# Scale scratch tiles of the activation quantiser moved into PSUM, and the delta matmul batches moved within the TensorE slot

A Trainium2 kernel in raw Bass, reviewed for correctness before it was run.

## The reference

~~~python
import numpy as np
import jax
import jax.numpy as jnp
def _softmax(x, axis=-1):
    return jax.nn.softmax(x, axis=axis)
def _gelu(x):
    return jax.nn.gelu(x, approximate=True)
def _silu(x):
    return jax.nn.silu(x)
def _sigmoid(x):
    return jax.nn.sigmoid(x)
def _layernorm(x, axis=-1, eps=1e-05):
    m = jnp.mean(x, axis=axis, keepdims=True)
    v = jnp.var(x, axis=axis, keepdims=True)
    return (x - m) / jnp.sqrt(v + eps)
def _scatter_add(tgt, idx, src, axis=0):
    return tgt.at[idx].add(src)
def _segment_sum(src, seg, n):
    return jax.ops.segment_sum(src, seg, n)
kernel_name = 'mk_cond_seq_d2_seqx_r2_607cf9'
def setup_inputs(seed: int=0):
    np.random.seed(seed)
    _w = jnp.asarray
    def _rec_inputs():
        import jax
        import jax.numpy as jnp
        _rk = jax.random.key(seed)
        x = -0.0003929 + 0.9999 * jax.random.normal(jax.random.fold_in(_rk, 1), (4, 1024, 512), jnp.float32)
        _lenS = 1024 - jax.random.randint(jax.random.fold_in(_rk, 7), (4,), 0, max(1, 1024 // 4) + 1, jnp.int32)
        _lenS2 = 1024 - jax.random.randint(jax.random.fold_in(_rk, 8), (4,), 0, max(1, 1024 // 4) + 1, jnp.int32)
        cond_256 = -0.0209273 + 1.04763 * jax.random.normal(jax.random.fold_in(_rk, 11), (4, 128), jnp.float32)
        return (x, cond_256)
    x, cond_256 = _rec_inputs()
    def _L0_cond_setup():
        import jax, jax.numpy as jnp
        import numpy as np
        EPS = 1e-06
        def act_quant(x):
            scale = 127.0 / jnp.clip(jnp.max(jnp.abs(x), axis=-1, keepdims=True), 1e-05, None)
            return jnp.clip(jnp.round(x * scale), -128.0, 127.0) / scale
        def weight_quant(w):
            scale = 1.0 / jnp.clip(jnp.mean(jnp.abs(w)), 1e-05, None)
            return jnp.clip(jnp.round(w * scale), -1.0, 1.0) / scale
        key = jax.random.key(seed)
        k0, k1, k2, k3, k4 = jax.random.split(key, 5)
        B, S, D, FF, C = (4, 2048, 512, 2048, 128)
        return {'x': jax.random.normal(k0, (B, S, D), jnp.float32), 'cond': jax.random.normal(k1, (B, C), jnp.float32), 'norm_w': jax.random.normal(k2, (D, C), jnp.float32) * 0.02, 'up_w': jax.random.normal(k3, (2 * FF, D), jnp.float32) * 0.02, 'down_w': jax.random.normal(k4, (D, FF), jnp.float32) * 0.02}
    _L0_cond_all = _L0_cond_setup()
    _L0_cond_in = {k: v for k, v in _L0_cond_all.items() if k in ('norm_w', 'up_w', 'down_w')}
    del _L0_cond_all
    def _L1_cond_setup():
        import jax, jax.numpy as jnp
        import numpy as np
        DIM = 512
        BN = 128
        H = 128
        DELTA_SCALE = 0.1
        key = jax.random.key(seed)
        ks = jax.random.split(key, 10)
        B, L = (16, 1024)
        def init(k, shape, fan_in):
            bound = 1.0 / np.sqrt(fan_in)
            return jax.random.uniform(k, shape, jnp.float32, -bound, bound)
        return {'x': jax.random.normal(ks[0], (B, L, DIM), jnp.float32), 'h_lang': jax.random.normal(ks[1], (B, H), jnp.float32), 'Wd': init(ks[2], (BN, DIM), DIM), 'bd': init(ks[3], (BN,), DIM), 'Wu': init(ks[4], (DIM, BN), BN), 'bu': init(ks[5], (DIM,), BN), 'Wdd': init(ks[6], (BN * DIM, H), H), 'bdd': init(ks[7], (BN * DIM,), H), 'Wdu': init(ks[8], (DIM * BN, H), H), 'bdu': init(ks[9], (DIM * BN,), H)}
    _L1_cond_all = _L1_cond_setup()
    _L1_cond_in = {k: v for k, v in _L1_cond_all.items() if k in ('Wd', 'bd', 'Wu', 'bu', 'Wdd', 'bdd', 'Wdu', 'bdu')}
    del _L1_cond_all
    return {'x': x, 'cond_256': cond_256, 'L0_cond_norm_w': _L0_cond_in['norm_w'], 'L0_cond_up_w': _L0_cond_in['up_w'], 'L0_cond_down_w': _L0_cond_in['down_w'], 'L1_cond_Wd': _L1_cond_in['Wd'], 'L1_cond_bd': _L1_cond_in['bd'], 'L1_cond_Wu': _L1_cond_in['Wu'], 'L1_cond_bu': _L1_cond_in['bu'], 'L1_cond_Wdd': _L1_cond_in['Wdd'], 'L1_cond_bdd': _L1_cond_in['bdd'], 'L1_cond_Wdu': _L1_cond_in['Wdu'], 'L1_cond_bdu': _L1_cond_in['bdu']}
def reference(x, cond_256, L0_cond_norm_w, L0_cond_up_w, L0_cond_down_w, L1_cond_Wd, L1_cond_bd, L1_cond_Wu, L1_cond_bu, L1_cond_Wdd, L1_cond_bdd, L1_cond_Wdu, L1_cond_bdu):
    import jax
    import jax.numpy as jnp
    def _L0_cond_ref(x, cond, norm_w, up_w, down_w):
        import jax, jax.numpy as jnp
        import numpy as np
        EPS = 1e-06
        def act_quant(x):
            scale = 127.0 / jnp.clip(jnp.max(jnp.abs(x), axis=-1, keepdims=True), 1e-05, None)
            return jnp.clip(jnp.round(x * scale), -128.0, 127.0) / scale
        def weight_quant(w):
            scale = 1.0 / jnp.clip(jnp.mean(jnp.abs(w)), 1e-05, None)
            return jnp.clip(jnp.round(w * scale), -1.0, 1.0) / scale
        scale = cond @ norm_w.T + 1.0
        ms = jnp.mean(x * x, axis=-1, keepdims=True)
        h = x * (scale[:, None, :] * jax.lax.rsqrt(ms + EPS))
        u = h @ up_w.T
        val, gate = jnp.split(u, 2, axis=-1)
        h = val * jax.nn.gelu(gate, approximate=False)
        hq = h + jax.lax.stop_gradient(act_quant(h) - h)
        wq = down_w + jax.lax.stop_gradient(weight_quant(down_w) - down_w)
        y = hq @ wq.T
        return y + x
    def _L1_cond_ref(x, h_lang, Wd, bd, Wu, bu, Wdd, bdd, Wdu, bdu):
        import jax, jax.numpy as jnp
        import numpy as np
        DIM = 512
        BN = 128
        H = 128
        DELTA_SCALE = 0.1
        B, L, D = x.shape
        dWd = ((h_lang @ Wdd.T + bdd) * DELTA_SCALE).reshape(B, BN, D)
        dWu = ((h_lang @ Wdu.T + bdu) * DELTA_SCALE).reshape(B, D, BN)
        Wd_b = Wd + dWd
        Wu_b = Wu + dWu
        down = jax.nn.relu(jnp.einsum('bld,bnd->bln', x, Wd_b) + bd)
        up = jnp.einsum('bln,bdn->bld', down, Wu_b) + bu
        return x + up
    x = _L0_cond_ref(x, cond_256, L0_cond_norm_w, L0_cond_up_w, L0_cond_down_w)
    x = _L1_cond_ref(x, cond_256, L1_cond_Wd, L1_cond_bd, L1_cond_Wu, L1_cond_bu, L1_cond_Wdd, L1_cond_bdd, L1_cond_Wdu, L1_cond_bdu)
    return x
_drawn_inputs = setup_inputs
def setup_inputs(seed=0):
    import zlib
    import numpy as np
    out = dict(_drawn_inputs(seed))
    spreads = {}
    factors = {'L1_cond_bd': 5.009}
    for name, (base, spread) in spreads.items():
        noise = np.random.default_rng([zlib.crc32(name.encode()), seed]).standard_normal(out[name].shape)
        drawn = base * np.exp(spread * noise) if base else spread * noise
        out[name] = jnp.asarray(drawn.astype(out[name].dtype))
    for name, factor in factors.items():
        out[name] = (out[name] * factor).astype(out[name].dtype)
    return out
~~~

## The kernel before

This version passed the check below.

Parts that the change does not touch are left out, as marked.

~~~python
from contextlib import ExitStack
import concourse.bass as bass
from concourse import mybir
F32 = mybir.dt.float32
F32R = mybir.dt.float32r
F16 = mybir.dt.float16
BF16 = mybir.dt.bfloat16
F8 = mybir.dt.float8e4
I32 = mybir.dt.int32
ALU = mybir.AluOpType
ACT = mybir.ActivationFunctionType
AX = mybir.AxisListType
P = 128
ROUND = 1.5 * 2.0 ** 23
DELTA_SCALE = 0.1
EPS = 1e-6
X_BITS = 9
EXPONENT = 0x7F800000
ONE_EXPONENT = 2.0 ** 23
W_BITS = 14
def conditioned_block(nc, x, cond, norm_w, up_w, down_w, Wd, bd, Wu, bu, Wdd, bdd, Wdu, bdu, out):
    NB, L, D = x.shape
    C = cond.shape[1]
    FF = down_w.shape[1]
    BN = Wd.shape[0]
    N = NB * L
    CH = 512
    NCH = N // CH
    TT = CH // P
    KD = D // P
    FT = FF // P
    HB = C // 32
    GROUPS = 12
    UNITS, HALVES, NATT = 96, 3, 4
    PARTS = 64
# ... lines 36 to 38 left out
    x1_dram = nc.dram_tensor("x1_scratch", (N, D), F32, kind="Internal").ap()
    delta_dram = nc.dram_tensor("delta_scratch", (GROUPS, P, 512), F32, kind="Internal").ap()
# ... lines 41 to 44 left out
    with ExitStack() as ctx:
        def sb(name, shape, dt):
            return ctx.enter_context(nc.sbuf_tensor(name, shape, dt))
        def sem(name):
            return ctx.enter_context(nc.semaphore(name))
# ... lines 50 to 54 left out
        q = qreg[:, :].bitcast(BF16).rearrange("p (f t) -> p f t", f=FT)
        x_split = sb("x_split", [P, 2, KD * CH], F32)
        x_halves = x_split[:, :, :].bitcast(F16).rearrange("p a (v k t) -> p a v k t", v=2, k=KD)
        xh = x_halves[:, :, 0]
        xl = x_halves[:, :, 1]
        xn = sb("xn", [P, TT, D], F32)
        xn_lo = xn[:, :, :].bitcast(F16)[:, :, 0:D]
        xn_hi = sb("xn_hi", [P, 2, D], F16)
        sc_row = sb("sc_row", [P, D], F32)
        xr = sb("xr", [P, 2, D], F32)
        bu_bc = sc_row
        g = sb("g", [P, 2, CH], F32)
        absrun = sb("absrun", [P, CH], F32)
        s_bc = sb("s_bc", [P, CH], F32)
        stage = sb("stage", [P, 512], F32)
        identf = sb("identf", [P, P], F32)
        identb = sb("identb", [P, P], BF16)
        ones = sb("ones", [P, P], F32)
        cond_rows = sb("cond_rows", [NB, C], F32)
        condT = sb("condT", [P, NB], F32)
        cond4 = sb("cond4", [P, HB, NB], F32)
        cond_diag = sb("cond_diag", [P, HB, 32], F32)
        sc = sb("sc", [P, KD, NB], F32)
        sc_now = sb("sc_now", [P, KD], F32)
        sc_abs = sb("sc_abs", [P, KD, NB], F32)
        absmax = sb("absmax", [P, 1], F32)
        allmax = sb("allmax", [P, 1], F32)
        max_diag = sb("max_diag", [1, 1], F32)
        max_row = sb("max_row", [1, 1], F32)
        pow2 = sb("pow2", [P, 1], F32)
        inv2 = sb("inv2", [P, 1], F32)
        desc = sb("desc", [P, 2 * FT], F32)
        wss = sb("wss", [P, 2 * FT], F32)
        wexp = sb("wexp", [P, 2 * FT], I32)
        winv = sb("winv", [P, 2 * FT], F32)
        ss = sb("ss", [P, TT], F32)
        rstd = sb("rstd", [P, TT], F32)
        mhalf = sb("mhalf", [P, TT], F32)
        m4 = sb("m4", [P, TT], F32)
        mc = sb("mc", [P, TT], F32)
        rs = sb("rs", [P, TT], F32)
        s4 = sb("s4", [P, TT], F32)
        fy = sb("fy", [P, TT], F32)
        wabs = sb("wabs", [P, 2 * TT], F32)
        unused = sb("unused_gelu", [P, 1], F32)
        wtot = sb("wtot", [P, 4], F32)
        bdc = sb("bdc", [P, 1], F32)
        with (nc.sbuf_tensor("delta_reg", [P, 19, 512], F32) as delta_reg,
              nc.sbuf_tensor("w_hi", [P, KD, 2 * FF], F16) as w_hi,
              nc.sbuf_tensor("w_lo", [P, KD, 2 * FF], F16) as w_lo):
            pass
        wd_lo = sb("wd_lo", [P, NB, D], F32R)
        wu_lo = sb("wu_lo", [P, KD, NB, BN], F32R)
        wd_first = sb("wd_first", [P, D], F32)
        wd_hi = sb("wd_hi", [P, NB - 1, D], F32R)
        wu_first = sb("wu_first", [P, D], F32)
        wu_hi = sb("wu_hi", [P, NB - 1, D], F32R)
        x1_hi = sb("x1_hi", [P, 2, KD, CH], F32R)
        out_own = sb("out_own", [P, 2, TT, D], F32)
        with nc.sbuf_tensor("x1T", [P, 2, KD, CH], F32) as x1T:
            pass
        x1_lo = sb("x1_lo", [P, 2, KD, CH], F32R)
        down_hi = sb("down_hi", [P, 2, CH], F32R)
        down_lo = sb("down_lo", [P, 2, CH], F32R)
        down_f32 = sb("down_f32", [P, 2, CH], F32)
        natT = delta_reg[:, 0:2 * NATT, :].rearrange("p (s k) (a m) -> p s k a m", k=2, a=HB)
        nat = delta_reg[:, 2 * NATT:2 * NATT + HALVES, :]
        part_w = delta_reg[:, 11:13, :].rearrange("p s (d h) -> p s d h", d=4)
        part_mul = delta_reg[:, 13:15, :].rearrange("p b (d h) -> p b d h", d=4)
        part_low = delta_reg[:, 15:17, :].rearrange("p s (b d h) -> p s b d h", b=NB, d=4)
        part_sum = delta_reg[:, 17:19, :].rearrange("p s e -> p (s e)").rearrange("p (b d) -> p b d", b=NB)
        cond_all = s_bc[:, :].rearrange("p (b h) -> p b h", b=NB)
        bank = [ctx.enter_context(nc.psum_tensor(f"bank{i}", [P, 512], F32)) for i in range(8)]
        GATE, VAL = [bank[0], bank[1]], [bank[2], bank[3]]
        Y, HY, TA, TB = bank[4:8]
        def upn(jj, i):
            o = (jj % 3) * 1024 + i * 512
            return qreg[:, o:o + 512]
        FIRST_SLOT, PAIRS = 11, 4
        def pieces(i):
            o = FIRST_SLOT + 2 * (i % PAIRS)
            return delta_reg[:, o:o + 2, :].rearrange("p s e -> p (s e)")
        pieces_q = xr[:, 0, :].bitcast(BF16)
        def down_rows(dt):
            o = (4, 8, 12, 8)[dt]
            return h[:, o:o + 4, :].rearrange("p a b -> p (a b)")
        base = [s_bc[:, :], xr[:, 0, :], qreg[:, 3072:3584], qreg[:, 3584:4096]]
        SPLIT = 3
        w_parts = delta_reg[:, 2 * NATT - 2:2 * NATT, :].rearrange("p s e -> p (s e)").bitcast(F16).rearrange("p (n v d) -> p n v d", n=2, v=2)
        def halves_done(jj, p):
            return 2 * jj + p + 1 if jj < SPLIT else SPLIT + jj + 1
        def w_bank(jj):
            return (VAL[1], GATE[1]) if jj == 1 else (Y, TB)
        def x_bank(k):
            return (GATE[1], TA, VAL[0], HY)[k]
        x1_buf = [xn[:, :, :], x_split[:, 0, :].rearrange("p (t d) -> p t d", t=TT), h[:, 8:12, :], h[:, 12:16, :]]
        out_buf = [out_own[:, 0, :, :], out_own[:, 1, :, :], h[:, 0:4, :], h[:, 4:8, :]]
        RING = 4
        delta_d = delta_reg[:, 0:4, :].rearrange("p s e -> p (s e)").rearrange("p (b d) -> p b d", b=NB)
        delta_u = delta_reg[:, 4:8, :].rearrange("p s e -> p (s e)").rearrange("p (k b n) -> p k b n", k=KD, b=NB)
        x1_bank = [GATE[0], VAL[0], GATE[1], VAL[1]]
        up_bank = [HY, TB, Y, TA]
        def first_bank(c, k):
            return (Y, HY)[k] if c == 1 and k < 2 else x1_bank[k]
        x1_order = (1, 2, 3, 0)
        cond_rep = xr[0:NB, 0, :]
        ident_ready, consts_ready = sem("ident_ready"), sem("consts_ready")
        small_in, base_in, cond_in = sem("small_in"), sem("base_in"), sem("cond_in")
        setup_pe, setup_act, setup_dve = (sem(n) for n in ("setup_pe", "setup_act", "setup_dve"))
        max_turned, max_found, max_spread = sem("max_turned"), sem("max_found"), sem("max_spread")
        desc_done, cond_spread, cond_turned, cond_copied, cond_ready, sc_copied = (sem(n) for n in ("desc_done", "cond_spread", "cond_turned", "cond_copied", "cond_ready", "sc_copied"))
        nat_in = [sem(f"nat_in{t}") for t in range(HALVES)]
        part_in = [sem(f"part_in{t}") for t in range(2)]
        cond_all_in, part_step, part_summed, layers_wide = sem("cond_all_in"), sem("part_step"), sem("part_summed"), sem("layers_wide")
# ... lines 169 to 184 left out
        gate_full, val_full, gelu_done, h_done, abs_done, max_done = (sem(n) for n in (
            "gate_full", "val_full", "gelu_done", "h_done", "abs_done", "max_done"))
        absrun_turned, max_read, scale_step, s_turned = (sem(n) for n in (
            "absrun_turned", "max_read", "scale_step", "s_turned"))
        h_scaled, q_done = sem("h_scaled"), sem("q_done")
        nat_turned, delta_mm, stage_full, stage_free = (sem(n) for n in (
# ... lines 191 to 205 left out
        TA_BASE = KD
        TA_SC = TA_BASE + 2
        TA_MEAN = TA_SC + 1
        TA_PIECE = TA_MEAN + 1
# ... lines 210 to 242 left out
        for n in range(FT - 3, FT * NCH):
            long_slot = n >= FT and 9 <= n % FT < 13
            for _ in range(1 + long_slot - (batch_end == n - 1)):
                if units < UNITS and batch_end != n:
                    unit_slots.setdefault(n, []).append(units)
                    units += 1
                    if units % NATT == 0:
                        batch_end = n
        def units_at(c, j):
            return unit_slots.get(FT * c + j, [])
        def batch_at(c, j):
            return [u // NATT for u in unit_slots.get(FT * c + j - 1, []) if u % NATT == NATT - 1]
        def batch_of(m):
# ... lines 256 to 262 left out
        def chunks(run):
            for c in range(NCH):
                run(c, c % 2, (c + 1) // 2 if c + 1 < NCH else None)
        @block.sync
        def _(sp):
# ... lines 268 to 356 left out
            def run(c, par, b):
                first, last = is_first(c), b is None
                for j in range(FT):
                    if first and j < FT - 4:
                        load_up(j + 4)
                    if first and j == 1:
                        load_rows(2)
                    if not last and j == (0 if first else 1):
                        load_x(c + 1)
                    if not last:
                        for t in lower_in(c, j):
                            turn_x_high(c + 1, t)
# ... lines 369 to 381 left out
                    if first and j == 11:
                        sp.wait_ge(ta_full, TA_BASE + 1)
                        sp.dma_start(s_bc[:, :], cond.rearrange("(a b) c -> a (b c)", a=1).to_broadcast([P, CH])).then_inc(cond_all_in, 16)
                        for v in range(HALVES):
                            load_nat(v)
                    for u in units_at(c, j):
                        for v in (2 * u + HALVES, 2 * u + HALVES + 1):
                            if v < 2 * UNITS:
# ... lines 390 to 392 left out
                    for i in parts_in(load_slots, FT * c + j):
                        load_part(i)
                    if not first:
                        if j in (7, 8):
                            load_xr(c - 1, j - 7)
                        if 10 <= j < 10 + TT:
                            store_x1(c - 1, j - 10)
                        if j in (11, 12):
                            load_xr(c - 1, j - 9)
                    for m in batch_at(c, j):
                        if m % 2 == 1:
                            store_stage(m)
# ... lines 405 to 454 left out
        def _(pool):
# ... lines 456 to 484 left out
            def run(c, par, b):
                if is_first(c):
                    norm_x(1)
                    pool.wait_ge(cond_all_in, 16)
                normed = is_first(c) or b is None
                for i in range(PARTS):
                    slot = sum_slots[max(i - 2, 0)]
                    if slot // FT == c:
                        if not normed and slot % FT >= 6:
                            norm_x(c + 1)
                            normed = True
# ... lines 496 to 514 left out
        def _(act):
# ... lines 516 to 570 left out
            def bias_pieces(i):
                if i == 0:
                    act.wait_ge(mean_step, 3)
                act.wait_ge(piece_in[i % PAIRS], 16 * (i // PAIRS + 1))
                act.activation(pieces(i), pieces(i), ACT.Copy, scale=wtot[:, 2:3], bias=ROUND).then_inc(piece_biased, 1)
            def read_sums(m):
                act.wait_ge(delta_mm, m + 2)
                act.wait_ge(stage_free, 16 * (m // 2 + 1))
                act.activation(stage[:, :], HY[:, :], ACT.Copy).then_inc(stage_full, 1)
            def run(c, par, b):
                first, last = is_first(c), b is None
                for j in range(FT):
                    n = FT * c + j
                    act.wait_ge(gate_full, n + 1)
                    if first:
                        act.wait_ge(desc_done, max(1, j))
                    if not (first and j < 2):
                        act.wait_ge(h_done, n - 1)
                    act.activation(g[:, j % 2, :], GATE[j % 2][:, :], ACT.Gelu,
# ... lines 590 to 594 left out
                    if first and 0 < j < FT - 3:
                        w_square(j + 3)
                    if not first and j < 8:
                        round_pair(c - 1, 2 * j)
                    if j < FT - 1:
# ... lines 600 to 606 left out
                    if first and j < 8:
# ... lines 608 to 610 left out
                        act.activation(half, half, ACT.Abs, accum_out=wabs[:, m:m + 1]).then_inc(rows_summed, 1)
                    if not last:
                        for t in squares_in(c, j):
                            square_x(c + 1, 1 - par, t)
# ... lines 615 to 618 left out
                    for i in pairs_turned(c, j):
                        copy_pieces(i)
                    for m in batch_at(c, j):
                        if m % 2 == 1:
                            read_sums(m)
# ... lines 624 to 687 left out
        def _(dve):
# ... lines 689 to 699 left out
            def w_scale(jj, halves=range(2)):
                for i in (1 - p for p in (halves if jj < SPLIT else (0,))):
                    m = 2 * jj + i
                    dve.tensor_scalar(upn(jj, i), upn(jj, i), winv[:, m:m + 1], None, ALU.mult).then_inc(w_scaled, 1)
            def scale_descales(a, b):
                dve.tensor_scalar(desc[:, a:b], desc[:, a:b], pow2[:, 0:1], 2.0 ** -X_BITS, ALU.mult, ALU.mult).then_inc(desc_done, 1)
            def w_lo_half(jj, halves=range(2)):
                if jj >= SPLIT:
                    dve.wait_ge(value_high, jj - SPLIT + 1)
                    dve.scalar_tensor_tensor(w_parts[:, jj % 2, 1, :], upn(jj, 0), winv[:, 2 * jj:2 * jj + 1], w_parts[:, jj % 2, 0, :],
                                             ALU.mult, ALU.subtract).then_inc(value_low, 1)
                    halves = (0,)
                for p in halves:
                    i = 1 - p
                    ft = jj + FT * i
                    cols = slice(ft * P, (ft + 1) * P)
                    dve.wait_ge(w_hi_done, halves_done(jj, p))
                    dve.tensor_tensor(w_lo[:, :, cols], w_bank(jj)[i][:, :].rearrange("p (k f) -> p k f", k=KD),
                                      w_hi[:, :, cols], ALU.subtract).then_inc(w_lo_done, 1)
            def mean_square(n):
                dve.wait_ge(x_squared, TT * (n + 1) - 1)
                dve.tensor_scalar(ss[:, :], ss[:, :], 1.0 / D, EPS, ALU.mult, ALU.add).then_inc(ms_done, 1)
            def x_lo_first(k):
                if k == 0:
                    dve.wait_ge(sc_copied, 1)
                dve.wait_ge(x_hi_done, k + 1)
                dve.scalar_tensor_tensor(xl[:, 0, k, :], x_bank(k)[:, :], sc_now[:, k:k + 1], xh[:, 0, k, :],
                                         ALU.mult, ALU.subtract).then_inc(ta_freed, 1)
            def scale_x(n, t, b):
                if t == 0:
                    dve.wait_ge(x_rstd, n + 2)
                    dve.wait_ge(ta_freed, ta_row(b) + 1)
                dve.scalar_tensor_tensor(xn[:, t, :], xn[:, t, :], rstd[:, t:t + 1], sc_row[:, :],
                                         ALU.mult, ALU.mult).then_inc(x_scaled, 1)
            def x_lower(n, t):
                dve.wait_ge(x_hi_done, KD + TT * (n - 1) + t + 1)
                dve.tensor_tensor(xn_lo[:, t, :], xn[:, t, :], xn_hi[:, t % 2, :], ALU.subtract).then_inc(x_lo_done, 1)
            def finish_max(c):
                dve.wait_ge(absrun_turned, c + 1)
                dve.tensor_reduce(m4[:, :], TB[:, :].rearrange("p (t f) -> p t f", t=TT), AX.X, ALU.max).then_inc(max_read, 1)
                dve.wait_ge(max_read, c + 1)
                dve.tensor_scalar(mc[:, :], m4[:, :], 1e-5, None, ALU.max).then_inc(scale_step, 1)
                dve.wait_ge(scale_step, 4 * c + 1)
                dve.reciprocal(rs[:, :], mc[:, :]).then_inc(scale_step, 1)
                dve.wait_ge(scale_step, 4 * c + 2)
                dve.tensor_scalar(s4[:, :], rs[:, :], 127.0, None, ALU.mult).then_inc(scale_step, 1)
                dve.tensor_scalar(fy[:, :], mc[:, :], wtot[:, 3:4], None, ALU.mult).then_inc(scale_step, 1)
            def quantise(c, k0):
                if k0 == 0:
                    dve.wait_ge(s_turned, c + 1)
                for k in (k0, k0 + 1):
                    dve.tensor_tensor(h[:, k, :], h[:, k, :], TB[:, :], ALU.mult).then_inc(h_scaled, 1)
            def quant_pieces(i):
                dve.wait_ge(piece_biased, i + 1)
                dve.tensor_scalar(pieces(i), pieces(i), ROUND + 1.0, ROUND - 1.0, ALU.min, ALU.max).then_inc(piece_quant, 1)
                if i > 0:
                    dve.wait_ge(ta_full, TA_PIECE + i)
                dve.wait_ge(piece_quant, 2 * i + 1)
                dve.tensor_scalar(pieces_q, pieces(i), ROUND, None, ALU.subtract).then_inc(piece_quant, 1)
            def turn_nat(u):
                t = u % NATT
                if u >= NATT:
                    dve.wait_ge(delta_mm, (u - NATT) // 4 + 2)
                for k in range(2):
                    v = 2 * u + k
                    dve.wait_ge(nat_in[v % HALVES], 16 * (v // HALVES + 1))
                    dve.transpose(natT[:, t, k, :, :].rearrange("p a (r e) -> p e a r", e=4),
                                  nat[:, v % HALVES, :]).then_inc(nat_turned, 1)
            def absolute_max(c, j):
                n = FT * c + j
                dve.wait_ge(abs_done, n + 1)
                if j == 0:
                    dve.tensor_copy(absrun[:, :], abs_tile(c, 0)).then_inc(max_done, 1)
                else:
                    dve.wait_ge(max_done, n)
                    dve.tensor_tensor(absrun[:, :], abs_tile(c, j), absrun[:, :], ALU.max).then_inc(max_done, 1)
            def sum_part(i):
                dve.wait_ge(part_step, 8 * i + 8)
                dve.tensor_reduce(part_sum[:, :, 4 * i:4 * i + 4], part_low[:, i % 2, :, :, :], AX.X, ALU.add).then_inc(part_summed, 1)
            def halves_of(ap, y):
                return ap.rearrange("p (a y d) -> p a y d", a=2, y=2)[:, :, y, :]
            def up_weights(b, w, base_w):
                dve.wait_ge(part_summed, PARTS)
                dve.scalar_tensor_tensor(halves_of(w, 1), part_sum[:, b, :].rearrange("p (a d) -> p a d", a=2), DELTA_SCALE,
                                         halves_of(base_w, 1), ALU.mult, ALU.add).then_inc(layers_wide, 1)
                dve.scalar_tensor_tensor(halves_of(w, 0), halves_of(TB[:, :], 0), DELTA_SCALE,
                                         halves_of(base_w, 0), ALU.mult, ALU.add).then_inc(layers_ready, 1)
            def layer_of_batch(b):
# ... lines 788 to 795 left out
                for i, (turned, base_w, hi, lo) in enumerate((
                        (HY[:, :], base_wd[:, :], wd_hi[:, b - 1, :], wd_lo[:, b, :]),
                        (TB[:, :], base_wu[:, :], wu_hi[:, b - 1, :], wu_lo[:, :, b, :]))):
                    dve.wait_ge(delta_turned, 2 * b + i + 1)
                    if b + i > 1:
# ... lines 801 to 822 left out
            def residual(c, t, bank):
# ... lines 824 to 827 left out
                else:
                    dve.wait_ge(xr_in[t % 2], 16 * (2 * c + t // 2 + 1))
                dve.wait_ge(scale_step, 4 * c + 4)
                dve.scalar_tensor_tensor(rows, bank[:, :], fy[:, t:t + 1], rows,
                                         ALU.mult, ALU.add).then_inc(y_done, 1)
            def turn_units(c, j):
                for u in units_at(c, j):
                    turn_nat(u)
            def run(c, par, b):
                first, last = is_first(c), b is None
                for j in range(FT):
                    n = FT * c + j
                    if not first and j == 0:
                        finish_max(c - 1)
                        if c == 1:
                            turn_units(0, FT - 1)
                        turn_units(c, j)
                    if not first and j < 8:
                        quantise(c - 1, 2 * j)
                    if j > 0:
                        absolute_max(c, j - 1)
                    if not first and 10 <= j < 10 + TT:
                        residual(c - 1, j - 10, Y)
                    if j > 0 and not first:
                        turn_units(c, j)
                    for i in parts_in(sum_slots, n):
# ... lines 854 to 856 left out
                    if first and j == 8:
                        dve.wait_ge(rows_summed, 2 * TT)
                        dve.reduce_sum(wtot[:, 0:1], wabs[:, :], AX.X).then_inc(mean_step, 1)
                    if first and 1 <= j < FT - 2:
                        w_lo_half(j + 2)
# ... lines 862 to 869 left out
                    if first:
                        dve.wait_ge(desc_done, max(1, j))
                    else:
                        dve.wait_ge(q_done, FT * (c - 1) + j + 1)
                    dve.scalar_tensor_tensor(h[:, j, :], VAL[j % 2][:, :], desc[:, 2 * j:2 * j + 1], g[:, j % 2, :],
                                             ALU.mult, ALU.mult).then_inc(h_done, 1)
                    if first and j == 8:
                        dve.wait_ge(ta_full, TA_MEAN + 1)
                        dve.tensor_scalar(wtot[:, 1:2], TA[:, 0:1], 1.0 / (D * FF), 1e-5, ALU.mult,
                                          ALU.max).then_inc(ta_freed, 1)
                        dve.wait_ge(ta_freed, TA_MEAN + 1)
                        dve.reciprocal(wtot[:, 2:3], wtot[:, 1:2]).then_inc(mean_step, 1)
                        dve.tensor_scalar(wtot[:, 3:4], wtot[:, 1:2], 1.0 / 127.0, None, ALU.mult).then_inc(mean_step, 1)
                    if first and j == 0:
                        w_lo_half(2)
# ... lines 885 to 896 left out
                    if first and j < FT - 1:
                        turn_units(c, j)
                    if not last:
                        if j == mean_slot(c):
                            mean_square(c + 1)
# ... lines 902 to 922 left out
            dve.wait_ge(setup_pe, 2)
            dve.tensor_scalar(sc[:, :, :], GATE[1][:, 0:KD * NB].rearrange("p (k b) -> p k b", k=KD), 1.0, None,
                              ALU.add).then_inc(setup_dve, 1)
            dve.wait_ge(setup_dve, 1)
            dve.scalar_tensor_tensor(sc_abs[:, :, :], sc[:, :, :], -1.0, sc[:, :, :], ALU.mult, ALU.max).then_inc(setup_dve, 1)
            dve.wait_ge(setup_dve, 2)
            dve.tensor_reduce(absmax[:, 0:1], sc_abs[:, :, :].rearrange("p k b -> p (k b)"), AX.X, ALU.max).then_inc(setup_dve, 1)
            dve.wait_ge(x_squared, 3)
            dve.wait_ge(x2_squared, 1)
            dve.tensor_scalar(ss[:, 2:4], ss[:, 2:4], 1.0 / D, EPS, ALU.mult, ALU.add).then_inc(ms_done, 1)
            dve.wait_ge(x_rstd, 1)
            for t in range(2):
                dve.tensor_scalar(xn[:, t, :], xn[:, t, :], rstd[:, t:t + 1], None, ALU.mult).then_inc(x_scaled, 1)
            dve.wait_ge(max_turned, 1)
            dve.tensor_reduce(max_row[:, :], VAL[1][0:1, 0:P], AX.X, ALU.max).then_inc(max_found, 1)
            dve.wait_ge(max_found, 1)
            dve.tensor_scalar(max_diag[:, :], identf[0:1, 0:1], max_row[:, 0:1], None, ALU.mult).then_inc(max_found, 1)
            dve.wait_ge(x_rstd, 2)
            dve.tensor_scalar(xn[:, 3, :], xn[:, 3, :], rstd[:, 3:4], None, ALU.mult).then_inc(x_scaled, 1)
            w_exponents(0)
            w_scale(0, (0,))
            dve.wait_ge(max_spread, 1)
            dve.tensor_scalar(allmax[:, :], VAL[1][:, P:P + 1], 2.0 ** -100, 2.0 ** 126, ALU.max, ALU.min).then_inc(setup_dve, 1)
            dve.wait_ge(setup_dve, 4)
            dve.tensor_scalar(pow2[:, :].bitcast(I32), allmax[:, :].bitcast(I32), EXPONENT, None, ALU.bitwise_and).then_inc(setup_dve, 1)
            dve.wait_ge(setup_dve, 5)
            dve.tensor_scalar(inv2[:, :].bitcast(I32), pow2[:, :].bitcast(I32), -1.0, 254.0 * ONE_EXPONENT, ALU.mult, ALU.add).then_inc(setup_dve, 1)
# ... lines 950 to 971 left out
            def quantise_last(k0):
                c = NCH - 1
                for k in (k0, k0 + 1):
                    dve.tensor_tensor(h[:, k, :], h[:, k, :], TB[:, :], ALU.mult).then_inc(h_scaled, 1)
                dve.wait_ge(h_scaled, FT * c + k0 + 1)
                dve.tensor_scalar(q[:, k0, :], h[:, k0, :], ROUND, ROUND, ALU.add, ALU.subtract).then_inc(q_done, 1)
# ... lines 978 to 992 left out
        def _(pe):
# ... lines 994 to 1028 left out
            def first_products():
# ... lines 1030 to 1069 left out
                turn_w(2)
            def delta_products(m):
                pe.wait_ge(nat_turned, 8 * m + 8)
                if m % 2 == 0:
# ... lines 1074 to 1090 left out
            def turn_delta_up(b):
                if b > 0:
                    pe.wait_ge(layers_ready, 2 * b)
                for k in range(0, KD, 2):
                    mm = pe.transpose(TB[:, k * P:(k + 1) * P], delta_u[:, k, b, :], identf[:, :])
                mm.then_inc(delta_turned, 1)
            def turn_absrun(c):
# ... lines 1098 to 1102 left out
                for t in range(TT):
                    mm = pe.transpose(TB[:, t * P:(t + 1) * P], absrun[:, t * P:(t + 1) * P], identf[:, :])
                mm.then_inc(absrun_turned, 1)
            def spread_scales(c):
                pe.wait_ge(scale_step, 4 * c + 3)
                for t in range(TT):
                    mm = pe.transpose(TB[:, t * P:(t + 1) * P], s4[:, t:t + 1].to_broadcast([P, P]), identf[:, :])
                mm.then_inc(s_turned, 1)
            def down_products(c, t):
                if t == 0:
                    pe.wait_ge(ta_freed, TA0)
                    pe.wait_ge(q_done, FT * (c + 1))
                if t > 0:
                    pe.wait_ge(y_done, TT * c + t)
                for f in range(FT):
                    mm = pe.matmul(Y[:, :], q[:, f, t * P:(t + 1) * P], wqT[:, f, :], start=(f == 0), stop=(f == FT - 1))
                mm.then_inc(y_full, 1)
            def last_down_products():
                for f in range(FT):
                    if f % 2 == 0:
                        pe.wait_ge(q_done, FT * (NCH - 1) + f // 2 + 1)
                    else:
                        pe.wait_ge(q_done_act, f // 2 + 1)
                    for t in range(TT):
                        mm = pe.matmul(x1_bank[t][:, :], q[:, f, t * P:(t + 1) * P], wqT[:, f, :], start=(f == 0), stop=(f == FT - 1))
                        if f == FT - 1:
                            mm.then_inc(y_full, 1)
            def run(c, par, b):
                first, last = is_first(c), b is None
                if not first:
                    for i in range(2):
                        pe.wait_ge(x_hi_turned[i], 32 * c)
                    pe.wait_ge(x_turned, 16 * TT * c)
                    pe.wait_ge(h_done, FT * c - 1)
                for j in range(FT):
                    n = FT * c + j
                    if first and j == 0:
                        first_products()
                        continue
                    if first:
                        pe.wait_ge(w_lo_done, halves_done(j, 0))
                    for m in batch_at(c, j):
                        delta_products(m)
                    if not (first and j < 2):
                        pe.wait_ge(gelu_done, n - 1)
                    up_products(par, FT + j, GATE[j % 2], gate_full)
                    if not first and j == 0:
                        turn_absrun(c - 1)
                    if last and 10 <= j < 14:
                        turn_delta_down(j - 10)
                    if first and j in (2, 3):
                        if j == 2:
                            pe.wait_ge(base_done, 2)
                        pe.wait_ge(ta_freed, TA_BASE + j - 2)
                        for k in range(KD):
                            mm = pe.transpose(TA[:, k * P:(k + 1) * P], base[2 * (j - 2)][:, k * P:(k + 1) * P], identf[:, :])
                        mm.then_inc(ta_full, 1)
                    if first and j + 2 < FT:
                        turn_w(j + 2)
                    if not (first and j < 2):
                        pe.wait_ge(max_done, n - 1)
                    if first:
                        if j < SPLIT:
                            pe.wait_ge(w_lo_done, halves_done(j, 1))
                        else:
                            pe.wait_ge(value_turned[j % 2], 32 * ((j - SPLIT) // 2 + 1))
                    up_products(par, j, VAL[j % 2], val_full)
                    if first and j == 8:
                        pe.wait_ge(mean_step, 1)
                        pe.wait_ge(ta_freed, TA_MEAN)
                        pe.matmul(TA[:, 0:1], ones[:, :], wtot[:, 0:1], start=True, stop=True).then_inc(ta_full, 1)
                    if last and 10 <= j < 14:
                        turn_delta_up(j - 10)
                    if not first and j == 0:
                        spread_scales(c - 1)
                    if row_in(c, j):
                        spread_row(b)
                    for i in pairs_turned(c, j):
                        turn_pieces(i)
                    if not first and 9 <= j < 9 + TT:
                        down_products(c - 1, j - 9)
            def keep_busy(count, bank=Y):
                for _ in range(count):
                    pe.matmul(bank[:, 0:P], identb[:, :], identb[:, :], start=True, stop=True)
            pe.wait_ge(ident_ready, 4)
            keep_busy(8)
            pe.wait_ge(cond_in, 16)
            pe.wait_ge(cond_spread, 1)
            pe.transpose(VAL[0][:, 0:NB], cond_rows[:, :], identf[0:NB, 0:NB]).then_inc(delta_mm, 1)
            for a in range(HB):
                mm = pe.transpose(VAL[0][:, NB * (a + 1):NB * (a + 2)], cond_rep[:, a * P:(a + 1) * P], identf[0:NB, 0:NB])
            mm.then_inc(cond_turned, 1)
            keep_busy(4)
            pe.wait_ge(small_in, 16)
            for k in range(KD):
                mm = pe.transpose(GATE[0][:, k * P:(k + 1) * P], g[:, 0, k * P:(k + 1) * P], identf[:, :])
            mm.then_inc(setup_pe, 1)
            keep_busy(6)
            pe.wait_ge(setup_act, 1)
            pe.wait_ge(cond_copied, 2)
            for k in range(KD):
                mm = pe.matmul(GATE[1][:, k * NB:(k + 1) * NB], g[:, 1, k * P:(k + 1) * P], condT[:, :], start=True, stop=True)
            mm.then_inc(setup_pe, 1)
            keep_busy(9)
            pe.wait_ge(setup_dve, 3)
            pe.wait_ge(consts_ready, 3)
            pe.matmul(VAL[1][0:1, 0:P], absmax[:, :], identf[:, :], start=True, stop=True).then_inc(max_turned, 1)
            keep_busy(4)
            for t in range(2):
                pe.wait_ge(x_scaled, t + 1)
                for k in range(KD):
                    pe.transpose(x_bank(k)[:, t * P:(t + 1) * P], xn[:, t, k * P:(k + 1) * P], identf[:, :])
            pe.wait_ge(max_found, 2)
            pe.matmul(VAL[1][:, P:P + 1], ones[0:1, :], max_diag[:, :], start=True, stop=True).then_inc(max_spread, 1)
# ... lines 1217 to 1241 left out
            def down_layer_first(c, bank, slices=range(KD)):
                pe.wait_ge(layers_ready, 2)
                for k in slices:
                    pe.wait_ge(x1T_done, KD * c + max(k + 1, 2 * c))
                    mm = pe.matmul(bank[:, :], wd_first[:, k * BN:(k + 1) * BN], x1T[:, c, k, :], start=(k == 0), stop=(k == KD - 1))
                    if k == KD - 1:
# ... lines 1248 to 1322 left out
INPUTS = ["x", "cond_256", "L0_cond_norm_w", "L0_cond_up_w", "L0_cond_down_w", "L1_cond_Wd", "L1_cond_bd", "L1_cond_Wu",
          "L1_cond_bu", "L1_cond_Wdd", "L1_cond_bdd", "L1_cond_Wdu", "L1_cond_bdu"]
def kernel(**inputs):
# ... lines 1326 to 1330 left out
    for name in INPUTS:
        a = np.ascontiguousarray(inputs[name])
        arrays[f"in_{name}"] = a
        args.append(nc.dram_tensor(f"in_{name}", a.shape, mybir.dt.from_np(a.dtype), kind="ExternalInput").ap())
    out = nc.dram_tensor("out_y", arrays["in_x"].shape, F32, kind="ExternalOutput").ap()
# ... lines 1336 to 1339 left out
~~~

## The change

The per-chunk maximum-to-scale chain in `finish_max` keeps its three small intermediates `m4`, `mc` and `rs` in the first twelve columns of PSUM bank `Y`, which is idle when a chunk starts, instead of in SBUF tiles. `s4` and `fy` stay in SBUF because a transpose and a per-partition scalar read them later. On TensorE the delta batches no longer stand ahead of the gate products. They run after the gate products when VectorE turns new units in the same slot, and otherwise after the value products, so the critical products start sooner.

~~~diff
--- before.py
+++ after.py
@@ -89,11 +89,8 @@
         winv = sb("winv", [P, 2 * FT], F32)
         ss = sb("ss", [P, TT], F32)
         rstd = sb("rstd", [P, TT], F32)
         mhalf = sb("mhalf", [P, TT], F32)
-        m4 = sb("m4", [P, TT], F32)
-        mc = sb("mc", [P, TT], F32)
-        rs = sb("rs", [P, TT], F32)
         s4 = sb("s4", [P, TT], F32)
         fy = sb("fy", [P, TT], F32)
         wabs = sb("wabs", [P, 2 * TT], F32)
         unused = sb("unused_gelu", [P, 1], F32)
@@ -126,8 +123,9 @@
         cond_all = s_bc[:, :].rearrange("p (b h) -> p b h", b=NB)
         bank = [ctx.enter_context(nc.psum_tensor(f"bank{i}", [P, 512], F32)) for i in range(8)]
         GATE, VAL = [bank[0], bank[1]], [bank[2], bank[3]]
         Y, HY, TA, TB = bank[4:8]
+        m4, mc, rs = (Y[:, TT * i:TT * (i + 1)] for i in range(3))
         def upn(jj, i):
             o = (jj % 3) * 1024 + i * 512
             return qreg[:, o:o + 512]
         FIRST_SLOT, PAIRS = 11, 4
@@ -735,16 +733,16 @@
                 dve.wait_ge(x_hi_done, KD + TT * (n - 1) + t + 1)
                 dve.tensor_tensor(xn_lo[:, t, :], xn[:, t, :], xn_hi[:, t % 2, :], ALU.subtract).then_inc(x_lo_done, 1)
             def finish_max(c):
                 dve.wait_ge(absrun_turned, c + 1)
-                dve.tensor_reduce(m4[:, :], TB[:, :].rearrange("p (t f) -> p t f", t=TT), AX.X, ALU.max).then_inc(max_read, 1)
+                dve.tensor_reduce(m4, TB[:, :].rearrange("p (t f) -> p t f", t=TT), AX.X, ALU.max).then_inc(max_read, 1)
                 dve.wait_ge(max_read, c + 1)
-                dve.tensor_scalar(mc[:, :], m4[:, :], 1e-5, None, ALU.max).then_inc(scale_step, 1)
+                dve.tensor_scalar(mc, m4, 1e-5, None, ALU.max).then_inc(scale_step, 1)
                 dve.wait_ge(scale_step, 4 * c + 1)
-                dve.reciprocal(rs[:, :], mc[:, :]).then_inc(scale_step, 1)
+                dve.reciprocal(rs, mc).then_inc(scale_step, 1)
                 dve.wait_ge(scale_step, 4 * c + 2)
-                dve.tensor_scalar(s4[:, :], rs[:, :], 127.0, None, ALU.mult).then_inc(scale_step, 1)
-                dve.tensor_scalar(fy[:, :], mc[:, :], wtot[:, 3:4], None, ALU.mult).then_inc(scale_step, 1)
+                dve.tensor_scalar(s4[:, :], rs, 127.0, None, ALU.mult).then_inc(scale_step, 1)
+                dve.tensor_scalar(fy[:, :], mc, wtot[:, 3:4], None, ALU.mult).then_inc(scale_step, 1)
             def quantise(c, k0):
                 if k0 == 0:
                     dve.wait_ge(s_turned, c + 1)
                 for k in (k0, k0 + 1):
@@ -1140,15 +1138,16 @@
                         first_products()
                         continue
                     if first:
                         pe.wait_ge(w_lo_done, halves_done(j, 0))
-                    for m in batch_at(c, j):
-                        delta_products(m)
                     if not (first and j < 2):
                         pe.wait_ge(gelu_done, n - 1)
                     up_products(par, FT + j, GATE[j % 2], gate_full)
                     if not first and j == 0:
                         turn_absrun(c - 1)
+                    if units_at(c, j):
+                        for m in batch_at(c, j):
+                            delta_products(m)
                     if last and 10 <= j < 14:
                         turn_delta_down(j - 10)
                     if first and j in (2, 3):
                         if j == 2:
@@ -1174,8 +1173,11 @@
                     if last and 10 <= j < 14:
                         turn_delta_up(j - 10)
                     if not first and j == 0:
                         spread_scales(c - 1)
+                    if not units_at(c, j):
+                        for m in batch_at(c, j):
+                            delta_products(m)
                     if row_in(c, j):
                         spread_row(b)
                     for i in pairs_turned(c, j):
                         turn_pieces(i)
~~~

## The check

The check is the build for the chip, then a run in the instruction-level simulator with its race detector on. The run must end, and the outputs must be finite and agree with the reference within bounds. The ways it can end:

A. it passes
B. a data race: two accesses to the same memory (SBUF, PSUM or DRAM) that nothing orders, a PSUM bank conflict among them
C. a semaphore race: a wait that different increments can meet, or an increment or clear that is not ordered with a wait and can change what the wait sees
D. deadlock or hang: instructions wait on each other for ever, whether the build finds the cycle, the simulator stops, or the run times out
E. NaN or inf turns up in an output or on the way
F. wrong values: finite, but they differ from the reference by more than the check allows
G. a read of memory that was never written or still holds another tile's data, or an access out of bounds
H. the build refuses the kernel: no space, an operand or instruction that the hardware rules do not allow, or a check of the builder such as low-precision accumulation
I. the chip stops the program with an error

## The review, before the run

**Operands.** `Y[:, TT*i:TT*(i+1)]` gives three disjoint fp32 column ranges, 0–3, 4–7 and 8–11. Each VectorE op in `finish_max` has one PSUM tensor input at most. The scalar `wtot[:, 3:4]` is in SBUF. Four-byte writes to PSUM are legal under the Trainium skill's page "PSUM — Partial Sum Buffer". `s4` stays in SBUF, where TensorE can read it. Safe.

**Chain inside `finish_max`.** `max_read` orders `m4` before `mc`. `scale_step` 4c+1 orders `mc` before `rs`, and 4c+2 orders `rs` before `s4`. `fy` reads `mc`, already complete at 4c+1. Counts are unchanged at four per chunk.

**Y in chunk 0.** `w_bank` uses Y only for value halves with `jj < SPLIT`, so `jj` 0 and 2. Their consumers finish early in chunk 0. The first `finish_max` runs in chunk 1 at j = 0.

**Y in chunks 1 to 7.**
- `down_products(c-1, t)` writes Y at j = 9..12, and `residual(..., Y)` reads it at j = 10..13.
- The next `finish_max` follows on the same VectorE queue, after those reads.
- The next Y matmul waits for `q_done` of all 16 tiles. Those need `h_scaled`, which VectorE raises after `fy`.
- The first matmul of each group has `start=True`, so the scratch values cannot be accumulated.

This is safe if in-order completion on VectorE counts as ordering. The old Y reuse appears to need the same.

**Delta batches.** Units start at slot 13. Batch 0 ends at slot 16, batch 1 at 21, batch 2 at 25, and the last (u95) at 109, so the last products run at slot 110, chunk 6, j = 14.
- A slot holding both a finished batch and new units is a long one, such as 26, 43 or 59. There `turn_nat` waits on `delta_mm`, and TensorE issues the batch after the gate products. Those need only `gelu_done >= n-1`, so there is no cycle.
- In the other slots VectorE has no unit to turn. The value products need only `max_done >= n-1`, produced in VectorE's slot n-1 or earlier.
- At j = 0, `spread_scales` needs `finish_max`, which needs only `turn_absrun`, already issued.
- `read_sums` in the same ACT slot waits for products that need only earlier ACT work.
- The two conditions are complementary, so every batch is issued once, in order. Once the batches start, HY has no other user until `turn_delta_down` in chunk 7.

**Least trusted: Y after the last chunk.** `finish_max(NCH-1)` must also run, in code not shown, and no `q_done`-guarded `down_products` follows it on Y. The last down products go to `x1_bank`, which is GATE and VAL. Y is then given to the second layer: `first_bank` returns `(Y, HY)[k]` for chunk 1, k < 2, and `up_bank` includes Y. `keep_busy` also defaults to Y, columns 0–127, exactly over the scratch.

The buffers suggest chunks 0 and 1 are filler for this gap. `x1_buf[0]` and `x1_buf[1]` are `xn` and `x_split[:, 0]`, free before the last quantisation, while chunks 2 and 3 need `h`. `down_layer_first` takes a partial `slices`, which fits work split around `last_down_products`. Chunk 1's use of Y and HY also fits, since GATE and VAL must be free for those products.

If the Y transposes come after `turn_absrun` and before `spread_scales`, they race with all of `m4`, `mc` and `rs`. If they come just after it, TensorE has waited only for `scale_step >= 4*c + 3`. The `fy` read of `mc` is increment 4c+4, so that read is still unordered. If they precede `turn_absrun`, the `m4` write can meet another engine's copy of Y into `x1T`. Each is a data race on the bank, and the old SBUF tiles could not meet it. The diff adds no wait for 4c+4 and changes nothing in the tail. It is safe only if hidden code orders every other use of Y either before the last `finish_max` starts or after the last scales are read.

**Numerics.** Same fp32 operations and constants.

Chances: A 38%, B 50%, C 1%, D 4%, E 1%, F 3%, G 1%, H 2%, I 0%.

Forecast: B

## The result

The version failed with a data race.

~~~text
PsumBankConflict: PSUM bank conflict (core 0): DVE WRITE(bank4) and the earlier Activation READ(bank4) both use PSUM bank 4, partitions 0-31, and nothing orders them: the earlier instruction is Activation instruction #657 and engine DVE is only synchronized with Activation instructions through #652. Two engines may not access one 2048-byte PSUM bank within the same 32-partition quadrant at the same time, reads included and whether or not their bytes overlap (here partitions 0-127 on Activation and 0-127 on DVE): the bank is one single-ported RAM per partition and the hardware does not arbitrate. On trn2 the NEFF runs to completion and NRT reports TRAINIUM_NC_ERROR_TYPE_PSUM_COLLISION (NRT_EXEC_COMPLETED_WITH_ERR, code 1004), a colliding read can return corrupted data and a colliding Activation or DVE write is mostly dropped; measured for every pairing of a PE write, an Activation read or write and a DVE read or write in one block, clean across quadrants and across banks. Order the two with a semaphore wait, or put them on different banks. (neuron-cc's scheduler fences such pairs, in a pass concourse does not run; Tile serializes the accesses to each PSUM bank.)
Prior Instruction I-3661 : ACT Activation wait:S[x1_turned]>=5 out=[dt.float32@x1T_set+2048:[[4096, 128], [1, 512]]] in=[dt.float32@bank4_set:[[512, 128], [1, 512]], 0, 1, 0] func=ActivationFunctionType.Copy  update:S[x1T_done]++1
Current Instruction I-6041 : DVE TensorReduce wait:S[absrun_turned]>=8 out=[dt.float32@bank4_set:[[512, 128], [1, 4]]] in=[dt.float32@bank7_set:[[512, 128], [128, 4], [1, 128]]] op=AluOpType.max axis=AxisListType.X  update:S[max_read]++1
Prior Instruction Traceback:
  File
~~~

## The repair

A later version passed the same check. Against the failing version:

~~~diff
--- before.py
+++ after.py
@@ -84,18 +84,19 @@
         pow2 = sb("pow2", [P, 1], F32)
         inv2 = sb("inv2", [P, 1], F32)
         desc = sb("desc", [P, 2 * FT], F32)
         wss = sb("wss", [P, 2 * FT], F32)
         wexp = sb("wexp", [P, 2 * FT], I32)
         winv = sb("winv", [P, 2 * FT], F32)
         ss = sb("ss", [P, TT], F32)
         rstd = sb("rstd", [P, TT], F32)
         mhalf = sb("mhalf", [P, TT], F32)
+        scale_tiles = sb("scale_tiles", [P, 3 * TT], F32)
         s4 = sb("s4", [P, TT], F32)
         fy = sb("fy", [P, TT], F32)
         wabs = sb("wabs", [P, 2 * TT], F32)
         unused = sb("unused_gelu", [P, 1], F32)
         wtot = sb("wtot", [P, 4], F32)
         bdc = sb("bdc", [P, 1], F32)
         with (nc.sbuf_tensor("delta_reg", [P, 19, 512], F32) as delta_reg,
               nc.sbuf_tensor("w_hi", [P, KD, 2 * FF], F16) as w_hi,
               nc.sbuf_tensor("w_lo", [P, KD, 2 * FF], F16) as w_lo):
@@ -118,19 +119,20 @@
         nat = delta_reg[:, 2 * NATT:2 * NATT + HALVES, :]
         part_w = delta_reg[:, 11:13, :].rearrange("p s (d h) -> p s d h", d=4)
         part_mul = delta_reg[:, 13:15, :].rearrange("p b (d h) -> p b d h", d=4)
         part_low = delta_reg[:, 15:17, :].rearrange("p s (b d h) -> p s b d h", b=NB, d=4)
         part_sum = delta_reg[:, 17:19, :].rearrange("p s e -> p (s e)").rearrange("p (b d) -> p b d", b=NB)
         cond_all = s_bc[:, :].rearrange("p (b h) -> p b h", b=NB)
         bank = [ctx.enter_context(nc.psum_tensor(f"bank{i}", [P, 512], F32)) for i in range(8)]
         GATE, VAL = [bank[0], bank[1]], [bank[2], bank[3]]
         Y, HY, TA, TB = bank[4:8]
-        m4, mc, rs = (Y[:, TT * i:TT * (i + 1)] for i in range(3))
+        def scale_tile(c, i):
+            return (scale_tiles if c == NCH - 1 else Y)[:, TT * i:TT * (i + 1)]
         def upn(jj, i):
             o = (jj % 3) * 1024 + i * 512
             return qreg[:, o:o + 512]
         FIRST_SLOT, PAIRS = 11, 4
         def pieces(i):
             o = FIRST_SLOT + 2 * (i % PAIRS)
             return delta_reg[:, o:o + 2, :].rearrange("p s e -> p (s e)")
         pieces_q = xr[:, 0, :].bitcast(BF16)
         def down_rows(dt):
@@ -727,18 +729,19 @@
                 if t == 0:
                     dve.wait_ge(x_rstd, n + 2)
                     dve.wait_ge(ta_freed, ta_row(b) + 1)
                 dve.scalar_tensor_tensor(xn[:, t, :], xn[:, t, :], rstd[:, t:t + 1], sc_row[:, :],
                                          ALU.mult, ALU.mult).then_inc(x_scaled, 1)
             def x_lower(n, t):
                 dve.wait_ge(x_hi_done, KD + TT * (n - 1) + t + 1)
                 dve.tensor_tensor(xn_lo[:, t, :], xn[:, t, :], xn_hi[:, t % 2, :], ALU.subtract).then_inc(x_lo_done, 1)
             def finish_max(c):
+                m4, mc, rs = (scale_tile(c, i) for i in range(3))
                 dve.wait_ge(absrun_turned, c + 1)
                 dve.tensor_reduce(m4, TB[:, :].rearrange("p (t f) -> p t f", t=TT), AX.X, ALU.max).then_inc(max_read, 1)
                 dve.wait_ge(max_read, c + 1)
                 dve.tensor_scalar(mc, m4, 1e-5, None, ALU.max).then_inc(scale_step, 1)
                 dve.wait_ge(scale_step, 4 * c + 1)
                 dve.reciprocal(rs, mc).then_inc(scale_step, 1)
                 dve.wait_ge(scale_step, 4 * c + 2)
                 dve.tensor_scalar(s4[:, :], rs, 127.0, None, ALU.mult).then_inc(scale_step, 1)
                 dve.tensor_scalar(fy[:, :], mc, wtot[:, 3:4], None, ALU.mult).then_inc(scale_step, 1)
~~~

## Which parts matter

Each of these was run through the same check:

- only the part of the repair at lines 93 to 93 (from `s4 = sb("s4", [P, TT], F32)`) of the failing version: failed with a data race, as before

## Why

**The fault.** The cause is `m4, mc, rs = (Y[:, TT * i:TT * (i + 1)] for i in range(3))`. It gives all eight trips of `finish_max` the same PSUM bank, and Y is not idle at the last one.

**Decoding the report.**
- `Y, HY, TA, TB = bank[4:8]`, so bank4 is Y and bank7 is TB.
- The VectorE instruction is a `TensorReduce` from bank7 to four columns of bank4. That is the `m4` write in `finish_max`.
- It waits for `absrun_turned` to reach 8, and the code says `dve.wait_ge(absrun_turned, c + 1)`, so c = 7. With N = 4 × 1024 and `CH = 512`, `NCH` is 8. This is the trip for the last chunk.
- The ScalarE instruction copies all 512 columns of bank4 into `x1T`. Its row pitch is 4096 elements and its offset 2048, which is `x1T[:, 1, 0, :]`.
- Its wait is `x1_turned` at 5, which is KD × 1 + 1: the first slice of chunk 1 of the second layer. `first_bank` puts that slice in Y, by `return (Y, HY)[k] if c == 1 and k < 2 else x1_bank[k]`.

**Order of events.** After the last Y residual of the loop, which belongs to chunk 6 and runs in chunk 7, Y passes to the second layer. TensorE transposes an `x1` slice into Y and ScalarE copies it out. VectorE then starts `finish_max(7)`.

Its `absrun_turned` wait proves that TensorE has transposed `absrun` into TB. It does not prove that the ScalarE copy has finished. The tool puts that copy at Activation instruction #657, while VectorE is synchronised only through #652. The `m4` write is therefore unordered with the copy. The bytes overlap too: columns 0–3 lie inside the 512 columns being copied.

**Why earlier trips are clean.** For c = 0 to 6, `finish_max(c)` runs at j = 0 of chunk c + 1. There the printed users of Y on either side are `down_products` and `residual`; before the first trip they are the `keep_busy` matmuls and the weight halves of chunk 0, through `w_bank`. The later version still uses Y for these seven trips and passes.

**The repair.** Three pieces act together:
- `scale_tiles`, an SBUF tile;
- `scale_tile`, which selects `scale_tiles` when `c == NCH - 1` and Y otherwise, and replaces the kernel-wide views;
- the line in `finish_max` that binds `m4`, `mc` and `rs` per trip.

The allocation run alone failed with the same race, because nothing yet used the tile. The selection and its use in `finish_max` are what move the last trip off Y, and they need the allocation to point at. This is a cure: in the tail VectorE's scratch no longer touches bank 4, so the reported pair has no access left to order. The waits on `max_read` and `scale_step` are unchanged and still order the chain.

The moved `delta_products` calls have nothing to do with the failure. The repair leaves them as they are and passes.

**Not settled.** The TensorE tail is not printed, so its order of the Y transposes and `turn_absrun(7)` is unknown. The run stopped at the first report. Whether `mc`, `rs` and the `fy` read would also have met later writes of Y, through `up_bank` or `keep_busy`, is not run. For that reason a single VectorE wait on `x1T_done` before the last `finish_max` cannot be vouched for either (not run).

## On a chip

Yes, if the two accesses overlap in time: the Trainium skill's page "PSUM — Partial Sum Buffer" says a ScalarE read beside a VectorE write in one bank and quadrant raises `PSUM_COLLISION` (status 1004) and that colliding reads mostly return wrong data. By the code, the bytes also overlap, so a `m4` write that landed after the transposes and before the copy would put maxima into columns 0–3 of that `x1T` slice.

## The review in hindsight

The review was right in letter and place. The deciding step was to ask who owns Y after the loop, under "Least trusted: Y after the last chunk", and to read `first_bank` and `up_bank` as evidence that the second layer takes the bank. Its sentence "the `m4` write can meet another engine's copy of Y into `x1T`" names the pair in the report: the `TensorReduce` into bank 4 and the ScalarE copy into `x1T`.

It tied that pair to the condition "If they precede `turn_absrun`". The report confirms the pair but does not show that TensorE order. The review also set the race beside two other cases, Y transposes before `spread_scales` and the `fy` read of `mc` against a later write, neither of which the run showed.

Its reading that chunks 1 to 7 are safe on Y agrees with the later version, which keeps Y for those trips and passes. Its finding that the delta batch move is safe agrees as well.

## What to carry to other kernels

When scratch moves into a PSUM bank because the bank is idle, list every owner of that bank from the first instruction to the tail, and check the last trip separately: after a loop, banks may be handed to the next layer through helper tables such as `first_bank`. A wait on one engine's semaphore by itself covers at most that engine's work up to the increment and what that engine had itself waited for by then, so a TensorE signal does not by itself prove that a ScalarE copy out of another bank is finished. Between two engines, the unit to order in PSUM is the bank and 32-partition quadrant, reads included, even for a four-column scratch.
